# A change to a kernel

A Trainium2 kernel in raw Bass. Each change is traced through the code before it is run; then its result is given, and at the end why.

## The inputs

From the reference program:

~~~python
kernel_name = 'mk_hybrid_d1_jaxref_r8_17b80a'
~~~

The reference program's inputs, by name, type and shape:

~~~text
L0_attn_a_x: float32 [8, 256, 128]
L0_attn_a_norm_w: float32 [128]
L0_attn_a_norm_b: float32 [128]
L0_attn_a_W_in: float32 [512, 128]
L0_attn_a_conv_w: float32 [256, 4]
L0_attn_a_conv_b: float32 [256]
L0_attn_a_W_dt: float32 [256, 256]
L0_attn_a_b_dt: float32 [256]
L0_attn_a_W_B: float32 [16, 256]
L0_attn_a_W_C: float32 [16, 256]
L0_attn_a_D: float32 [256]
L0_attn_a_A_log: float32 [256, 16]
L0_attn_a_W_out: float32 [128, 256]
L0_attn_b_W_attn: float32 [128, 384]
L0_attn_b_b_attn: float32 [384]
L0_attn_b_W_proj: float32 [128, 128]
L0_attn_b_b_proj: float32 [128]
L0_ffn_Wr1: float32 [128, 32]
L0_ffn_br1: float32 [32]
L0_ffn_Wr2: float32 [32, 8]
L0_ffn_br2: float32 [8]
L0_ffn_Ws1: float32 [128, 512]
L0_ffn_bs1: float32 [512]
L0_ffn_Ws2: float32 [512, 128]
L0_ffn_bs2: float32 [128]
L0_ffn_We1: float32 [8, 128, 512]
L0_ffn_be1: float32 [8, 512]
L0_ffn_We2: float32 [8, 512, 128]
L0_ffn_be2: float32 [8, 128]
~~~

## The kernel

This version passes the check below. Parts that the changes do not touch are left out, as marked.

~~~python
from contextlib import ExitStack
import math
import concourse.bass as bass
from concourse import mybir
P = 128
F32 = mybir.dt.float32
BF16 = mybir.dt.bfloat16
U32 = mybir.dt.uint32
ALU = mybir.AluOpType
ACT = mybir.ActivationFunctionType
AX_X = mybir.AxisListType.X
def hybrid_block_kernel(nc, t, out):
    B, S, C = t["L0_attn_a_x"].shape
    T = B * S
    NT = T // P
    NCH, CT = 4, NT // 4
    CW = CT * P
    BPC = CW // S
    DI, NS = t["L0_attn_a_A_log"].shape
    KC = t["L0_attn_a_conv_w"].shape[1]
    NE, _, FI = t["L0_ffn_We1"].shape
    NI = FI // P
    RH = t["L0_ffn_Wr1"].shape[1]
    NH, HD = 16, C // 16
    NG, GH = 4, 4
    QT = S // P
    EPS = 1e-5
    assert C == P and DI == 2 * P and BPC == 2 and QT == 2 and NG * GH == NH
    with ExitStack() as ctx:
        def sb(name, shape, dt=F32):
            return ctx.enter_context(nc.sbuf_tensor(name, shape, dt))
        def sem(name):
            return ctx.enter_context(nc.semaphore(name))
        bank = [ctx.enter_context(nc.psum_tensor(f"bank{i}", [P, 512], F32)) for i in range(8)]
        X = sb("X", [P, NT, C])
        D = sb("D", [P, NT, C])
        U = sb("U", [P, NT, C])
# ... lines 38 to 40 left out
        ident = sb("ident", [P, P])
# ... lines 42 to 44 left out
        stage = sb("stage", [P, 2, CT, C])
        xnT = sb("xnT", [P, 2, CW])
# ... lines 47 to 49 left out
        st_r = sb("st_r", [P, NT])
# ... lines 51 to 81 left out
        NB, UB = -(-((2 * T + NE * (P - 1)) // P) // 4) * 4, 4
# ... lines 83 to 113 left out
        more = w_nat[:, 768:896].rearrange("p (e n) -> p e n", e=NE)
# ... lines 115 to 140 left out
        wat = sb("wat", [P, 3 * C])
        ra = arena[:, 8192:8320].rearrange("p (h i) -> p h i", h=2 * NH)
        rb = arena[:, 8320:8448].rearrange("p (h i) -> p h i", h=2 * NH)
        wqk = sb("wqk", [P, 2 * NH, 32])
        bat = arena[0:1, 9888:9888 + 2 * C]
        rope = arena[:, 10144:10400].rearrange("p (q h i) -> p q h i", q=2, h=2 * NH)
        bra = arena[0:1, 8448:8576].rearrange("p (h i) -> p h i", h=2 * NH)
        brb = arena[0:1, 8576:8704].rearrange("p (h i) -> p h i", h=2 * NH)
# ... lines 149 to 152 left out
        bqk = sb("bqk", [P, 2 * NG])
        bv = sb("bv", [P, C])
        bpj = sb("bpj", [P, C])
        wpj = sb("wpj", [P, C])
        qblk = arena[:, 0:8192].rearrange("p (s g j t) -> p s g j t", s=2, g=NG, j=GH)
        PR = arena[:, 8192:8192 + 3072].rearrange("p (s n) -> p s n", s=2)
        PT = arena[:, 11264:11264 + 3072].rearrange("p (s n) -> p s n", s=2)
        kT = arena[:, 14336:16384].rearrange("p (s g t) -> p s g t", s=2, g=NG)
        va = U[:].rearrange("p n c -> p (n c)").rearrange("p (s q h d) -> p s q h d", s=2, q=QT, h=NH)
        ngm = sb("ngm", [P, 2, QT, GH])
        conv_f = conv[:].rearrange("p s h t -> p (s h t)")
        oT = conv_f[:, 0:2 * S].rearrange("p (s t) -> p s t", s=2)
        rden = sb("rden", [P, 2, QT, GH])
        yat = conv_f[:, 2 * S:4 * S].rearrange("p (s q h d) -> p s q h d", s=2, q=QT, h=NH)
        yT = conv_f[:, 4 * S:6 * S].rearrange("p (s t) -> p s t", s=2)
        ld_x = sem("ld_x")
        ld_a = sem("ld_a")
        ld_f = sem("ld_f")
        ld_b = sem("ld_b")
        n_ld = {"x": 0, "a": 0, "f": 0, "b": 0}
        st_hole = sem("st_hole")
        st_zero = sem("st_zero")
        st_wbc = sem("st_wbc")
        st_tr = sem("st_tr")
        st_cp = sem("st_cp")
        st_const = sem("st_const")
        st_A = sem("st_A")
        st_rope = sem("st_rope")
# ... lines 181 to 187 stand in the diff
            return bass.ds(c * n, n)
        def bcast(ap, n):
            return ap.unsqueeze(ap.ndim).broadcast_to(list(ap.shape) + [n])
        act_steps = sem("act_steps")
        pool_steps = sem("pool_steps")
        def apart(engine, steps=act_steps):
            engine.sem_inc(steps, 1)
        LN = {k: {q: sem(f"{k}_{q}") for q in ("m", "c", "q", "v", "s", "r")} for k in ("ln0", "ln1", "lnf0", "lnb", "lnf1")}
        def ln_vector(v, k, src, dst):
            s = LN[k]
            nc.vector.tensor_reduce(st_sum[:], src, AX_X, ALU.add).then_inc(s["m"], 1)
            v.wait_ge(s["m"], 1)
            nc.vector.tensor_scalar(st_mean[:], st_sum[:], 1.0 / C, None, ALU.mult).then_inc(s["m"], 1)
            v.wait_ge(s["m"], 2)
            nc.vector.tensor_tensor(dst, src, bcast(st_mean[:], C), ALU.subtract).then_inc(s["c"], 1)
            v.wait_ge(s["q"], 1)
            nc.vector.tensor_reduce(st_sum[:], SQ[:].rearrange("p (n c) -> p n c", c=C), AX_X,
                                    ALU.add).then_inc(s["v"], 1)
            v.wait_ge(s["s"], 1)
            nc.vector.reciprocal(st_r[:], st_sd[:]).then_inc(s["r"], 1)
            v.wait_ge(s["r"], 1)
        def ln_scalar(a, k, src):
# ... lines 210 to 213 left out
            nc.scalar.activation(st_sd[:], st_sum[:], ACT.Sqrt, bias=eps_t[:, 0:1], scale=1.0 / C).then_inc(s["s"], 1)
        eps_t = sb("eps_t", [P, 1])
        one_t = sb("one_t", [P, 1])
        m1_st, m1_tr, m1_xn, m1_xz, m1_xe, m1_ze, m1_cd, m1_cv, m1_xc = (
            sem("m1_" + q) for q in ("st", "tr", "xn", "xz", "xe", "ze", "cd", "cv", "xc"))
        m2_mm, m2_ab, m2_ex, m2_re, m2_hi, m2_r, m2_md, m2_st, m2_ln = (
            sem("m2_" + q) for q in ("mm", "ab", "ex", "re", "hi", "r", "md", "st", "ln"))
        m3_dt, m3_dx, m3_a, m3_bb, m3_cb, m3_cs, m3_b, m3_sc, m3_hc, m3_ns, m3_ya, m3_y, m3_o, m3_x = (
            sem("m3_" + q) for q in ("dt", "dx", "a", "bb", "cb", "cs", "b", "sc", "hc", "ns", "ya", "y", "o", "x"))
        FS = {q: sem(f"f_{q}") for q in (
            "st", "tr", "xt", "r1", "r1s", "lg", "g", "ge", "ga", "mk", "pf", "ix", "eb", "py", "pd", "sc",
            "l1", "h", "l2", "x", "ld0", "ld1", "ld2", "ld3", "bt", "bx", "wc", "b1", "bh", "b2", "by", "bd", "so0", "so1", "so2", "so3", "dn")}
# ... lines 226 to 233 stand in the diff
                    step(i, j)
            for j in range(UB):
                step(NB // UB - 1, j)
        def exists(i, j):
            return j < UB or not isinstance(i, int)
        XB, RB = (0, 1, 6, 7), (2, 3, 4, 2)
        def ffn_scalar(a, k, ln):
            f = FS
            ln_scalar(a, ln, D)
            for c in range(NCH):
                a.wait_ge(f["tr"], c + 1 + k * RUN["tr"])
                nc.scalar.activation(xT[:, cols(c)], bank[XB[c]][:], ACT.Copy).then_inc(f["xt"], 1)
            a.wait_ge(f["st"], NCH + k * RUN["st"])
            for q in range(2):
                nc.scalar.activation(pay[:, q, :, 0:C], D[:], ACT.Copy).then_inc(f["py"], 1)
            a.wait_ge(f["ge"], 1 + k * RUN["ge"])
            nc.scalar.activation(gex[:], gex[:], ACT.Exp).then_inc(f["ga"], 1)
            a.wait_ge(f["ge"], 2 + k * RUN["ge"])
            nc.scalar.activation(wk[:, 1, :], wk[:, 0, :], ACT.Exp, scale=1.0 / 2).then_inc(f["ga"], 1)
            with a.Fori(0, NCH // 2) as i:
                for s in range(2):
                    c = 2 * i + s
                    a.wait_ge(f["l2"], c + 1 + k * RUN["l2"])
                    for b in range(NI):
                        a.wait_ge(f["l1"], c * NI + b + 1 + k * RUN["l1"])
                        nc.scalar.activation(hsT[s][:, b, :], bank[b][:], ACT.Silu,
                                             bias=b1s[:, b:b + 1]).then_inc(f["h"], 1)
            def x_out(i, j):
                a.wait_ge(f["bt"], i * UB + j + 1 + UB + k * RUN["bt"])
                nc.scalar.activation(xbT[:, j % UB, :], bank[j % 2][:, 0:P], ACT.Copy).then_inc(f["bx"], 1)
            def hidden(i, j):
                a.wait_ge(f["wc"], i * UB + j + 1 + k * RUN["wc"])
                a.wait_ge(f["b1"], i * UB + j + 1 + k * RUN["b1"])
                for b in range(NI):
                    last = nc.scalar.activation(hbT[:, j % UB, b, :], bank[2 + j % 2][:, b * P:(b + 1) * P], ACT.Silu,
                                                bias=wst[j % UB][:, FI + b:FI + b + 1])
                last.then_inc(f["bh"], 1)
            def step(i, j):
                if exists(i, j + 2):
                    x_out(i, j + 2)
                if exists(i, j + 1):
                    hidden(i, j + 1)
            x_out(0, 0)
            x_out(0, 1)
            hidden(0, 0)
            each_block(a, step)
        def ffn_pool(p, k):
# ... lines 281 to 289 left out
            for n in range(NT):
                for q in range(2):
                    nc.gpsimd.indirect_dma_start(slots[k], bass.IndirectOffsetOnAxis(ap=slot[:, q, n:n + 1], axis=0),
                                                 pay[:, q, n, :], None).then_inc(f["sc"], 16)
            with p.Fori(0, NB // UB) as i:
# ... lines 295 to 301 left out
        def ffn_sync(sp, k):
            f = FS
            sp.wait_ge(f["sc"], 16 * 2 * NT + k * RUN["sc"])
            with sp.Fori(0, NB // UB) as i:
                for u in range(UB):
                    n = i * UB + u
                    sp.wait_ge(f["bt"], n + 1 + k * RUN["bt"])
                    sp.wait_ge(f["bd"], n + 1 + k * RUN["bd"])
                    sp.dma_start(xrow[:, u, :], slots[k][bass.ds(n * P, P), :]).then_inc(f[f"ld{u}"], 16)
            for u in range(UB):
                sp.wait_ge(f[f"so{u}"], 16 * (NB // UB) + 16 + k * RUN["so"])
            yv = results.rearrange("(q n p) c -> p q n c", q=2, p=P)
            for c in range(NCH):
                for q in range(2):
                    sp.dma_start(yin[:, q, c * CT:(c + 1) * CT, :],
                                 yv[:, q, c * CT:(c + 1) * CT, :]).then_inc(f[f"ld{c}"], 16)
        def ffn_vector(v, k, ln):
            f = FS
            ln_vector(v, ln, X[:], D[:])
            for c in range(NCH):
                nc.vector.tensor_tensor(D[:, c * CT:(c + 1) * CT, :], D[:, c * CT:(c + 1) * CT, :],
                                        bcast(st_r[:, c * CT:(c + 1) * CT], C), ALU.mult).then_inc(f["st"], 1)
# ... lines 324 to 413 left out
            def step(i, j):
                if exists(i, j + 1):
                    where(i, j + 1)
                result(i, j)
                if exists(i, j + UB - 1):
                    weights(i, j + UB - 1)
# ... lines 420 to 427 left out
            for c in range(NCH):
                v.wait_ge(f[f"ld{c}"], (k + 1) * RUN["ld"])
                for q in range(2):
                    for n in range(c * CT, (c + 1) * CT):
                        if q:
                            v.wait_ge(f["dn"], n + c * CT + 1 + k * RUN["dn"])
                        nc.vector.scalar_tensor_tensor(out=X[:, n, :], in0=yin[:, q, n, :], scalar=wk[:, 3 - q, n:n + 1],
                                                       in1=X[:, n, :], op0=ALU.mult, op1=ALU.add).then_inc(f["dn"], 1)
            v.wait_ge(f["dn"], 2 * NT + k * RUN["dn"])
            assert g[0] == (k + 1) * RUN["g"]
        def ffn_tensor(pe, k):
            f = FS
            for c in range(NCH):
                pe.wait_ge(f["st"], c + 1 + k * RUN["st"])
                for n in range(CT):
                    last = nc.tensor.transpose(bank[XB[c]][:, n * P:(n + 1) * P], D[:, c * CT + n, :], ident[:])
                last.then_inc(f["tr"], 1)
# ... lines 445 to 469 left out
            def shared2(c):
                pe.wait_ge(f["h"], c * NI + NI + NI + k * RUN["h"])
                pe.wait_ge(f["x"], c + 1 + k * RUN["x"])
                for n in range(CT):
# ... lines 474 to 488 left out
            def turn(i, j):
                pe.wait_ge(f[f"ld{j % UB}"], 16 * (i + j // UB + 1) + k * RUN["ld"])
                pe.wait_ge(f["bx"], i * UB + j + 1 + k * RUN["bx"])
                nc.tensor.transpose(bank[j % 2][:, 0:P], xrow[:, j % UB, 0:C], ident[:]).then_inc(f["bt"], 1)
# ... lines 493 to 508 left out
                                            start=(b == 0), stop=(b == NI - 1))
                last.then_inc(f["b2"], 1)
            def step(i, j):
                if exists(i, j + 2):
                    turn(i, j + 2)
                if exists(i, j + 1):
                    layer1(i, j + 1)
                layer2(i, j)
            turn(0, 0)
# ... lines 518 to 530 stand in the diff
        def probsT(g, kt):
# ... lines 532 to 591 stand in the diff
                nc.vector.reciprocal(rden[:, g % 2, :, :], o[:, :, :, HD]).then_inc(f["rd"], 1)
# ... lines 593 to 664 stand in the diff
                        last = nc.tensor.matmul(bank[6][32 * j:32 * j + 32, kt * P:S], va[:, s, kt, GH * g + j, :],
                                                probsT(g, kt)[:, j, :], start=(kt == 0), stop=(kt == QT - 1),
                                                tile_position=(0, 32 * j), skip_group_check=True)
# ... lines 668 to 735 stand in the diff
            xv = t["L0_attn_a_x"].rearrange("b (q p) c -> p (b q) c", p=P)
            for c in range(NCH):
                sp.dma_start(X[:, c * CT:(c + 1) * CT, :], xv[:, c * CT:(c + 1) * CT, :]).then_inc(ld_x, 16)
            def load(key, s, dst, src, **how):
                sp.dma_start(dst, src, **how).then_inc(s, 16)
                n_ld[key] += 16
            def rows(v):
                return v.rearrange("(a n) -> a n", a=1)
            def column(dst, v, h=1):
                load("a", ld_a, dst, v.rearrange("(h p) -> p h", h=h), allow_slow_non_contiguous=True)
            load("a", ld_a, ident[:], t["c_ident"])
# ... lines 747 to 757 left out
            sp.wait_ge(st_wbc, 1)
# ... lines 759 to 761 left out
            load("b", ld_b, wat[:], t["L0_attn_b_W_attn"])
            load("b", ld_b, rope, t["c_rope"].partition_broadcast(P))
            load("b", ld_b, bat, rows(t["L0_attn_b_b_attn"])[:, 0:2 * C])
            load("b", ld_b, bv[:], t["L0_attn_b_b_attn"][2 * C:3 * C].partition_broadcast(P))
            load("b", ld_b, bpj[:], t["L0_attn_b_b_proj"].partition_broadcast(P))
            load("b", ld_b, wpj[:], t["L0_attn_b_W_proj"])
# ... lines 768 to 780 left out
            load("f", ld_f, br1[:], t["L0_ffn_br1"].rearrange("(p a) -> p a", a=1))
            load("f", ld_f, br2[:], t["L0_ffn_br2"].partition_broadcast(P))
            load("f", ld_f, iota[:], t["c_iota"].partition_broadcast(P))
            load("f", ld_f, iotaP[:], t["c_iotaP"].partition_broadcast(P))
            load("f", ld_f, fresh[:], t["c_fresh"].partition_broadcast(P))
            load("f", ld_f, dest[:], t["c_dest"])
            load("f", ld_f, tri[:], t["c_tri"])
            ffn_sync(sp, 0)
            ffn_sync(sp, 1)
# ... lines 790 to 797 stand in the diff
            pool.sem_inc(m3_hc, 4)
            nc.gpsimd.memset(hole[:, 0:C], 0.0).then_inc(st_hole, 1)
            nc.gpsimd.memset(hole[:, C:SW], float(4 * T)).then_inc(st_hole, 1)
            pool.wait_ge(st_hole, 2)
            half = NB // 2
            for u in range(UB):
                nc.gpsimd.dma_start(slots[u // 2].rearrange("(n p) w -> p n w", p=P)[:, u % 2 * half:(u % 2 + 1) * half, :],
                                    hole[:].unsqueeze(1).broadcast_to([P, half, SW])).then_inc(FS[f"so{u}"], 16)
            nc.gpsimd.memset(wbc_n, 0.0).then_inc(st_wbc, 1)
# ... lines 807 to 811 left out
            nc.gpsimd.memset(wqk[:], 0.0).then_inc(st_zero, 1)
# ... lines 813 to 816 left out
            nc.gpsimd.tensor_copy(identb[:], ident[:]).then_inc(st_const, 1)
            nc.gpsimd.tensor_copy(sel[:], sel_f).then_inc(st_const, 1)
            pool.wait_ge(ld_b, LOADED_B)
            nc.gpsimd.tensor_copy(cmask[:].rearrange("p (j k) -> p j k", k=P),
                                  cmask_f.unsqueeze(1).broadcast_to([P, 512 // P, P])).then_inc(st_const, 1)
            pool.wait_ge(ld_b, LOADED_B)
            n = 0
            for w, wa, wb, o in ((wat[:, 0:2 * C], ra, rb, wqk[:, :, 0:HD]),
                                 (bat, bra, brb, bqk_r[:, :, 0:HD])):
                p = w.shape[0]
                pair = w.rearrange("p (h i two) -> p h i two", h=2 * NH, two=2)
                turned = o.rearrange("p h (i two) -> p h i two", two=2)
                cos, sin = rope[0:p, 0, :, :], rope[0:p, 1, :, :]
                for first, second, op in ((0, 1, ALU.subtract), (1, 0, ALU.add)):
                    nc.gpsimd.tensor_tensor(wa, pair[:, :, :, first], cos, ALU.mult).then_inc(st_rope, 1)
                    nc.gpsimd.tensor_tensor(wb, pair[:, :, :, second], sin, ALU.mult).then_inc(st_rope, 1)
                    n += 2
                    pool.wait_ge(st_rope, n)
                    nc.gpsimd.tensor_tensor(turned[:, :, :, first], wa, wb, op).then_inc(st_rope, 1)
                    n += 1
                    pool.wait_ge(st_rope, n)
            with pool.Fori(0, NCH) as c:
                for n in range(NS):
                    pool.wait_ge(m3_cs, c * NS + n + 1 + 2)
                    for h in range(2):
                        k = 2 * n + h
                        pool.wait_ge(m3_sc, c * 2 * NS + k + 1 + NR)
                        nc.gpsimd.tensor_tensor(hst[:, k % NR, :], hst[:, k % NR, :], Csb[:, n % 2, :],
                                                ALU.mult).then_inc(m3_hc, 1)
            pool.wait_ge(m3_x, 2 * NCH)
            nc.gpsimd.memset(arena[:, 0:8192], 0.0).then_inc(st_qz, 1)
            nc.gpsimd.memset(va, 0.0).then_inc(st_qz, 1)
            pool.wait_ge(st_qz, 2)
            nc.gpsimd.memset(va[:, :, :, :, HD:HD + 1], 1.0).then_inc(st_qz, 1)
            ffn_pool(pool, 0)
            ffn_pool(pool, 1)
        @block.scalar
        def _(act):
            act.sem_inc(m1_xe, 4)
            act.sem_inc(m1_ze, 2)
            act.sem_inc(m1_xc, 4)
            act.sem_inc(m2_ab, 4)
            act.sem_inc(m2_hi, 2)
            act.sem_inc(m3_cs, 2)
# ... lines 861 to 867 stand in the diff
            ln_scalar(act, "ln1", D)
            act.wait_ge(ld_a, LOADED_A)
            with act.Fori(0, NCH // 2) as i:
                for s in range(2):
                    c = 2 * i + s
                    act.wait_ge(m1_tr, c + 1 + 2)
                    nc.scalar.activation(xnT[:, s, :], bank[6 + s][:], ACT.Identity, bias=nb[:, 0:1],
                                         scale=nw[:, 0:1]).then_inc(m1_xn, 1)
                    act.wait_ge(m1_cv, 2 * c + 2)
                    for h in range(2):
                        act.wait_ge(m1_xz, 4 * c + h + 1)
                        nc.scalar.activation(xpad[:, s, h, :, KC - 1:KC - 1 + S],
                                             bank[2 * s + h][:].rearrange("p (b t) -> p b t", b=BPC),
                                             ACT.Copy).then_inc(m1_xe, 1)
# ... lines 882 to 891 left out
            nc.scalar.activation(Am[:], Am[:], ACT.Exp).then_inc(st_A, 1)
            with act.Fori(0, NCH // 2) as i:
                for s in range(2):
                    c = 2 * i + s
                    for h in range(2):
                        act.wait_ge(m2_mm, 3 * c + h + 1)
                        apart(act)
                        nc.scalar.activation(dt_[:, h, cols(c)], bank[2 * s + h][:], ACT.Abs,
                                             bias=bdt[:, h:h + 1]).then_inc(m2_ab, 1)
                    act.wait_ge(m2_mm, 3 * c + 3)
                    apart(act)
                    nc.scalar.activation(BCs[:, cols(c)], bank[4 + s][:], ACT.Copy).then_inc(m2_hi, 1)
                    for h in range(2):
                        act.wait_ge(m2_ab, 2 * c + h + 1 + 4)
                        apart(act)
                        nc.scalar.activation(dt_[:, h, cols(c)], dt_[:, h, cols(c)], ACT.Exp,
                                             scale=-1.0).then_inc(m2_ex, 1)
            act.wait_ge(m2_ex, 2 * NCH)
            for h in range(2):
                nc.scalar.activation(dt_[:, h, :], dt_[:, h, :], ACT.Ln, bias=one_t[:, 0:1]).then_inc(m2_ln, 1)
            with act.Fori(0, NCH) as c:
                act.wait_ge(st_A, 2)
                for n in range(NS):
                    act.wait_ge(m3_cb, c * NS + n + 1)
                    act.wait_ge(m3_hc, c * 2 * NS + 2 * n + 2)
                    nc.scalar.activation(Csb[:, n % 2, :], bank[2 + n % 2][:], ACT.Copy).then_inc(m3_cs, 1)
                    for h in range(2):
# ... lines 919 to 922 left out
                        nc.scalar.activation(decay[:, k % NR, :, 1:S],
                                             dt_[:, h, cols(c)].rearrange("p (b t) -> p b t", b=BPC)[:, :, 1:S],
                                             ACT.Exp, scale=Am[:, h, n:n + 1]).then_inc(m3_a, 1)
# ... lines 926 to 928 left out
        @block.vector
        def _(v):
            v.sem_inc(m1_cv, 4)
            v.sem_inc(m2_re, 4)
            v.sem_inc(m2_r, 2)
            v.sem_inc(m3_sc, NR)
            v.sem_inc(m3_b, 4)
            v.sem_inc(m3_ya, 2)
# ... lines 937 to 944 stand in the diff
            v.wait_ge(LN["ln0"]["r"], 2)
            ln_vector(v, "ln1", U[:], D[:])
            for n, dst in enumerate((winT[:].rearrange("p a b -> p (a b)"), wdtT[:].rearrange("p a b c -> p (a b c)"),
                                     wboT[:].rearrange("p a b -> p (a b)"))):
                v.wait_ge(st_tr, n + 1)
                nc.vector.tensor_copy(dst, bank[n][:, 0:dst.shape[1]]).then_inc(st_cp, 1)
            v.wait_ge(ld_a, LOADED_A)
            with v.Fori(0, NCH // 2) as i:
                for s in range(2):
                    c = 2 * i + s
                    v.wait_ge(m1_tr, c + 1)
                    nc.vector.tensor_tensor(stage[:, s, :, :], D[:, chunk(c), :], bcast(st_r[:, chunk(c)], C),
                                            ALU.mult).then_inc(m1_st, 1)
                for s in range(2):
                    c = 2 * i + s
                    for k in range(KC):
                        for h in range(2):
                            src = xpad[:, s, h, :, k:k + S]
                            dst = conv[:, s, h, :].rearrange("p (b t) -> p b t", b=BPC)
                            if k == 0:
                                v.wait_ge(m1_xe, 2 * c + h + 1 + 4)
                                v.wait_ge(m1_xc, 2 * c + h + 1)
                                nc.vector.tensor_scalar(dst, src, cw[:, h, 0:1], cb[:, h:h + 1], ALU.mult,
                                                        ALU.add).then_inc(m1_cd, 1)
                                continue
                            v.wait_ge(m1_cd, c * (2 * KC - 2) + 2 * k + h - 1)
                            last = nc.vector.scalar_tensor_tensor(out=dst, in0=src, scalar=cw[:, h, k:k + 1], in1=dst,
                                                                  op0=ALU.mult, op1=ALU.add)
# ... lines 973 to 978 left out
            nc.vector.tensor_copy(bqk[:], bank[6][:, 0:2 * NG]).then_inc(st_bqc, 1)
            v.wait_ge(st_A, 1)
            nc.vector.tensor_scalar(Am[:], Am[:], -1.0, None, ALU.mult).then_inc(st_A, 1)
            with v.Fori(0, NCH // 2) as i:
                for s in range(2):
                    c = 2 * i + s
                    for h in range(2):
                        v.wait_ge(m2_ab, 2 * c + h + 1 + 4)
                        nc.vector.tensor_scalar(dtx[:, h, cols(c)], bank[2 * s + h][:], bdt[:, h:h + 1], 0.0, ALU.add,
# ... lines 988 to 997 left out
            with v.Fori(0, NCH) as c:
                for h in range(2):
                    v.wait_ge(m2_ln, h + 1)
                    nc.vector.tensor_tensor(dt_[:, h, cols(c)], dt_[:, h, cols(c)], dtx[:, h, cols(c)], ALU.add)\
                        .then_inc(m3_dt, 1)
                for h in range(2):
                    v.wait_ge(m3_dt, 2 * c + h + 1)
                    nc.vector.tensor_tensor(dtx[:, h, cols(c)], dt_[:, h, cols(c)], xc[:, h, cols(c)], ALU.mult)\
# ... lines 1006 to 1015 left out
                for k in range(2 * NS):
# ... lines 1017 to 1021 left out
                    nc.vector.tensor_tensor_scan(hst[:, k % NR, :], decay[:, k % NR, :, :].rearrange("p b t -> p (b t)"),
                                                 inp[:, k % NR, :], 0.0, ALU.mult, ALU.add).then_inc(m3_sc, 1)
                for h in range(2):
                    v.wait_ge(m3_ns, c * 2 * NS + 2 * NS - 1 + h + NR)
                    nc.vector.scalar_tensor_tensor(out=ybuf[:, h, :], in0=xc[:, h, cols(c)], scalar=Dv[:, h:h + 1],
                                                   in1=bank[4 + h][:], op0=ALU.mult, op1=ALU.add).then_inc(m3_ya, 1)
# ... lines 1028 to 1032 left out
                nc.vector.tensor_tensor(U[:, chunk(c), :], bank[6][:].rearrange("p (n c) -> p n c", c=C),
                                        U[:, chunk(c), :], ALU.add).then_inc(m3_x, 1)
# ... lines 1035 to 1043 left out
        def _(pe):
# ... lines 1045 to 1051 left out
            pe.sem_inc(AS["ot"], 2)
# ... lines 1053 to 1068 left out
            with pe.Fori(0, NCH // 2) as i:
# ... lines 1070 to 1075 left out
                for s in range(2):
                    c = 2 * i + s
                    pe.wait_ge(m1_xn, c + 1)
                    for e in range(4):
                        if e < 2:
                            dst = bank[2 * s + e]
                            pe.wait_ge(m1_xe, 2 * c + e + 1)
                        else:
                            dst = bank[4 + e - 2]
# ... lines 1085 to 1149 left out
def _constants():
    import numpy as np
    P, NS, NE, NH, HD = 128, 16, 8, 16, 8
# ... lines 1153 to 1183 left out
~~~

## The check

Each version is built for the chip and then run in the instruction-level simulator with its race detector on. The run must end, and the outputs must be finite and agree with the reference within bounds. A version can fail by a data race, a semaphore race, a deadlock, NaN or inf, wrong values, a read of memory that it has not written, or a refusal by the build. The simulator fills memory that was never written with NaN and refuses most reads of bytes that still belong to an earlier tile. The race detector takes semaphore waits and drains, with what follows from them, as order. Queue order serves between TensorE's matmuls and transposes, except in the row-tile case below; on another engine it does not order a compute instruction's write after an earlier compute instruction's read, whatever the distance. It also counts as data races, when nothing orders them, two engines on one PSUM bank and 32-partition quadrant, reads included; two matmuls from different row tiles of one tiling mode into one bank and quadrant; and two Pool instructions in which different Q7 cores both read or both write the same 16 partitions, the cores being counted from each operand's start partition. A wait on an engine's compute instruction covers its earlier compute instructions. Most reads of SBUF or PSUM bytes last written under another tensor's name are refused, padding included.

## Change 1, to the kernel above

~~~diff
--- before.py
+++ after.py
@@ -181,7 +181,7 @@
         st_bq = sem("st_bq")
         st_bqc = sem("st_bqc")
         st_qz = sem("st_qz")
-        s_out = sem("s_out")
+        out_done = sem("out_done")
         def chunk(c, n=CT):
             return bass.ds(c * n, n)
         def cols(c, n=CW):
@@ -226,8 +226,8 @@
         RUN = dict(st=NCH, tr=NCH, xt=NCH, r1=NCH, r1s=NCH, lg=NCH, g=2 * NT + 26, ge=2, ga=2, mk=1, pf=2, ix=1, eb=1,
                    py=2, pd=2, sc=16 * 2 * NT, l1=NCH * NI, h=NCH * NI, l2=NCH, x=NCH + 1, ld=16 * (NB // UB + 2), bt=NB, bx=NB, wc=NB,
                    b1=NB, bh=NB, b2=NB, by=NB, bd=NB, so=16 * NB // UB, dn=2 * NT)
-        AS = {q: sem(f"a_{q}") for q in ("st", "tr", "ln", "q", "k", "v", "ve", "s", "m", "se", "t", "te", "o", "oe",
-                                         "ot", "rd", "y", "yt", "ye", "p", "x", "xb")}
+        AS = {q: sem(f"a_{q}") for q in ("st", "tr", "q", "k", "v", "s", "m", "sa", "sv", "t", "ta", "tv", "o", "oe",
+                                         "ot", "rd", "y", "yt", "p", "xb")}
         def each_block(engine, step):
             with engine.Fori(0, NB // UB - 1) as i:
                 for j in range(UB):
@@ -518,13 +518,42 @@
             turn(0, 1)
             layer1(0, 0)
             each_block(pe, step)
-        KU = QU = NG // 2
-        SU, TU = KU + 3 * NG, QU + 3 * NG
+        SQ0, SK0 = 6, 8
+        TX, TV, TY, TP = 3, 7, 14, 15
         HQ = [(0, 0, GH), (1, 0, GH // 2), (1, GH // 2, GH // 2)]
-        def s_bank(s, u):
-            return bank[(SU * s + u) % 4]
-        def t_bank(u):
-            return bank[4 + u % 2]
+        def s_unit(g, r):
+            return (0, 3 * (g - 2) + r) if g >= 2 else (-1, 10 + 3 * g + r)
+        def t_unit(g, r):
+            return (0, 4, 8, 11)[g] + r
+        def owners(units, dve):
+            n, outs = {"v": 0, "a": 0}, []
+            for u in range(units):
+                who = "v" if u in dve else "a"
+                n[who] += 1
+                outs.append((who, n[who]))
+            return outs, n
+        S_OUT, S_N = owners(16, (SQ0, SQ0 + 1))
+        T_OUT, T_N = owners(16, (0, 1, 4, 5, TV, 8, 9, 11, 12, TP))
+        CREDIT = {"sa": S_N["a"] - 8, "ta": T_N["a"] - 1, "tv": T_N["v"] - 1}
+        def s_out(b, u):
+            who, n = S_OUT[u]
+            return AS["s" + who], (b + 1) * S_N[who] + n
+        def t_out(b, u):
+            who, n = T_OUT[u]
+            return AS["t" + who], (b + 1) * T_N[who] + n
+        def s_free(b, u):
+            return s_out(b, u - 4) if u >= 4 else s_out(b - 1, u + 12)
+        def t_free(b, u):
+            return t_out(b, u - 2) if u >= 2 else t_out(b - 1, u + 14)
+        def exps_done(b, g):
+            step, u = s_unit(g, 2)
+            return s_out(b + step, u)
+        def each_batch(engine, step):
+            with engine.Fori(0, B // 2 - 1) as i:
+                for s in range(2):
+                    step(2 * i + s, s, True)
+            step(B - 2, 0, True)
+            step(B - 1, 1, False)
         def probs(s, g, qt):
             kw = (qt + 1) * P
             return PR[:, g % 2, GH * P * qt:GH * P * qt + GH * kw].rearrange("p (j k) -> p j k", k=kw)
@@ -532,60 +561,102 @@
             qw = S - kt * P
             at = 0 if kt == 0 else GH * S
             return PT[:, g % 2, at:at + GH * qw].rearrange("p (j q) -> p j q", q=qw)
+        def pt_part(g, r):
+            return (probsT(g, 0)[:, :, 0:P], probsT(g, 0)[:, :, P:S], probsT(g, 1))[r]
         def attention_scalar(a):
             f = AS
             ln_scalar(a, "lnb", D)
-            def exps(b, s, g):
+            def exps(b, g):
                 a.wait_ge(f["t"], b * 3 * NG + 3 * g + 3)
                 for r, (qt, j0, nj) in enumerate(HQ):
                     a.wait_ge(f["m"], b * 3 * NG + 3 * g + r + 1)
                     kw = (qt + 1) * P
                     for j in range(nj):
-                        last = nc.scalar.activation(probs(s, g, qt)[:, j0 + j, :],
-                                                    s_bank(s, KU + 3 * g + r)[:, j * kw:(j + 1) * kw], ACT.Exp,
+                        last = nc.scalar.activation(probs(0, g, qt)[:, j0 + j, :],
+                                                    bank[s_unit(g, r)[1] % 4][:, j * kw:(j + 1) * kw], ACT.Exp,
                                                     bias=ngm[:, g % 2, qt, j0 + j:j0 + j + 1])
-                    last.then_inc(f["se"], 1)
-            def o_out(b, s, g):
+                    last.then_inc(f["sa"], 1)
+            def pt_out(b, g):
+                a.wait_ge(f["o"], b * NG + g + 1)
+                a.wait_ge(f["t"], b * 3 * NG + 3 * g + 3 + 6)
+                nc.scalar.activation(pt_part(g, 2), bank[4 + t_unit(g, 2) % 2][:].rearrange("p (j q) -> p j q", q=P),
+                                     ACT.Copy).then_inc(f["ta"], 1)
+            def o_out(b, g):
                 a.wait_ge(f["ot"], b * NG + g + 1)
                 a.wait_ge(f["o"], b * NG + g + 1 + 2)
                 nc.scalar.activation(oT[:, g % 2, :], bank[6][:, 0:S], ACT.Copy).then_inc(f["oe"], 1)
-            with a.Fori(0, B // 2) as i:
-                for s in range(2):
-                    b = 2 * i + s
-                    a.wait_ge(f["tr"], b + 1)
-                    nc.scalar.activation(xnT[:, s, 0:S], bank[7][:, 0:S], ACT.Copy).then_inc(f["ln"], 1)
-                    for u in range(KU):
-                        a.wait_ge(f["k"], b * KU + u + 1)
-                        for w in range(2):
-                            g = 2 * u + w
-                            last = nc.scalar.activation(kT[:, s, g, :], s_bank(s, u)[:, w * S:(w + 1) * S],
-                                                        ACT.Identity, bias=bqk[:, NG + g:NG + g + 1])
-                        last.then_inc(f["se"], 1)
-                    exps(b, s, 0)
-                    exps(b, s, 1)
-                    exps(b, s, 2)
-                    o_out(b, s, 0)
-                    exps(b, s, 3)
-                    for g in range(1, NG):
-                        o_out(b, s, g)
-                    a.wait_ge(f["yt"], b + 1)
-                    nc.scalar.activation(yT[:, s, :], bank[7][:, 0:S], ACT.Copy).then_inc(f["ye"], 1)
+            def x_out(b, s):
+                a.wait_ge(f["tr"], b + 1)
+                nc.scalar.activation(xnT[:, s, 0:S], bank[4 + TX % 2][:, 0:S], ACT.Copy).then_inc(f["ta"], 1)
+            def k_out(b, s):
+                for u in range(NG // 2):
+                    a.wait_ge(f["k"], b * (NG // 2) + u + 1)
+                    for w in range(2):
+                        g = 2 * u + w
+                        last = nc.scalar.activation(kT[:, s, g, :], bank[(SK0 + u) % 4][:, w * S:(w + 1) * S],
+                                                    ACT.Identity, bias=bqk[:, NG + g:NG + g + 1])
+                    last.then_inc(f["sa"], 1)
+            def step(b, s, more):
+                exps(b, 1)
+                pt_out(b, 0)
+                if more:
+                    x_out(b + 1, 1 - s)
+                exps(b, 2)
+                o_out(b, 0)
+                pt_out(b, 1)
+                exps(b, 3)
+                o_out(b, 1)
+                pt_out(b, 2)
+                o_out(b, 2)
+                if more:
+                    k_out(b + 1, 1 - s)
+                pt_out(b, 3)
+                o_out(b, 3)
+                if more:
+                    exps(b + 1, 0)
+                a.wait_ge(f["yt"], b + 1)
+                nc.scalar.activation(yT[:, s, :], bank[4 + TY % 2][:, 0:S], ACT.Copy).then_inc(f["ta"], 1)
+            x_out(0, 0)
+            k_out(0, 0)
+            exps(0, 0)
+            each_batch(a, step)
         def attention_vector(v):
             f = AS
             ln_vector(v, "lnb", X[:], D[:])
-            def maxima(b, s, g):
-                v.wait_ge(f["se"], b * SU + 3 * g + 3)
+            def rows_out(b, s):
+                nc.vector.tensor_tensor(stage[:, s, 0:QT, :], D[:, chunk(b, QT), :], bcast(st_r[:, chunk(b, QT)], C),
+                                        ALU.mult).then_inc(f["st"], 1)
+            def maxima(b, g):
+                step, u = s_unit(g, 2)
+                v.wait_ge(*exps_done(b if g >= 2 else b - 1, (g - 2) % NG))
                 for r, (qt, j0, nj) in enumerate(HQ):
                     v.wait_ge(f["s"], b * 3 * NG + 3 * g + r + 1)
-                    sc = s_bank(s, KU + 3 * g + r)[:].rearrange("p (j k) -> p j k", j=nj)
+                    sc = bank[s_unit(g, r)[1] % 4][:].rearrange("p (j k) -> p j k", j=nj)
                     nc.vector.tensor_reduce(ngm[:, g % 2, qt, j0:j0 + nj], sc, AX_X, ALU.max,
                                             negate=True).then_inc(f["m"], 1)
-            def pt_out(b, s, g):
+            def pt_out(b, g):
                 v.wait_ge(f["o"], b * NG + g + 1)
-                for r, dst in enumerate((probsT(g, 0)[:, :, 0:P], probsT(g, 0)[:, :, P:S], probsT(g, 1))):
+                for r in range(2):
                     v.wait_ge(f["t"], b * 3 * NG + 3 * g + r + 1 + 6)
-                    nc.vector.tensor_copy(dst, t_bank(QU + 3 * g + r)[:].rearrange("p (j q) -> p j q", q=P))\
-                        .then_inc(f["te"], 1)
+                    nc.vector.tensor_copy(pt_part(g, r),
+                                          bank[4 + t_unit(g, r) % 2][:].rearrange("p (j q) -> p j q", q=P))\
+                        .then_inc(f["tv"], 1)
+            def q_out(b, s):
+                for u in range(NG // 2):
+                    v.wait_ge(f["q"], b * (NG // 2) + u + 1)
+                    for j in range(GH):
+                        r = slice(32 * j, 32 * j + 32)
+                        last = nc.vector.tensor_tensor(
+                            qblk[r, s, 2 * u:2 * u + 2, j, :],
+                            bank[(SQ0 + u) % 4][r, :].rearrange("p (w t) -> p w t", w=2),
+                            bcast(bqk[r, 2 * u:2 * u + 2], S), ALU.add)
+                    last.then_inc(f["sv"], 1)
+            def v_out(b, s):
+                v.wait_ge(f["v"], b + 1)
+                nc.vector.tensor_tensor(
+                    va[:, s, :, :, 0:HD], bank[4 + TV % 2][:, 0:S].rearrange("p (q h d) -> p q h d", q=QT, h=NH),
+                    bv[:].rearrange("p (h d) -> p h d", h=NH).unsqueeze(1).broadcast_to([P, QT, NH, HD]),
+                    ALU.add).then_inc(f["tv"], 1)
             def norm(b, s, g):
                 v.wait_ge(f["ot"], b * NG + g + 1 + 2)
                 o = bank[7][:, (g % 2) * S:(g % 2 + 1) * S].rearrange("p (qt j d) -> p qt j d", qt=QT, j=GH)
@@ -593,72 +664,71 @@
                 v.wait_ge(f["rd"], b * NG + g + 1)
                 nc.vector.tensor_tensor(yat[:, s, :, GH * g:GH * (g + 1), :], o[:, :, :, 0:HD],
                                         bcast(rden[:, g % 2, :, :], HD), ALU.mult).then_inc(f["y"], 1)
-            with v.Fori(0, B // 2) as i:
-                for s in range(2):
-                    b = 2 * i + s
-                    nc.vector.tensor_tensor(stage[:, s, 0:QT, :], D[:, chunk(b, QT), :], bcast(st_r[:, chunk(b, QT)], C),
-                                            ALU.mult).then_inc(f["st"], 1)
-                for s in range(2):
-                    b = 2 * i + s
-                    for u in range(QU):
-                        v.wait_ge(f["q"], b * QU + u + 1)
-                        for j in range(GH):
-                            r = slice(32 * j, 32 * j + 32)
-                            last = nc.vector.tensor_tensor(
-                                qblk[r, s, 2 * u:2 * u + 2, j, :], t_bank(u)[r, :].rearrange("p (w t) -> p w t", w=2),
-                                bcast(bqk[r, 2 * u:2 * u + 2], S), ALU.add)
-                        last.then_inc(f["te"], 1)
-                    v.wait_ge(f["v"], b + 1)
-                    nc.vector.tensor_tensor(
-                        va[:, s, :, :, 0:HD], bank[6][:, 0:S].rearrange("p (q h d) -> p q h d", q=QT, h=NH),
-                        bv[:].rearrange("p (h d) -> p h d", h=NH).unsqueeze(1).broadcast_to([P, QT, NH, HD]),
-                        ALU.add).then_inc(f["ve"], 1)
-                    maxima(b, s, 0)
-                    maxima(b, s, 1)
-                    pt_out(b, s, 0)
-                    maxima(b, s, 2)
-                    pt_out(b, s, 1)
-                    maxima(b, s, 3)
-                    norm(b, s, 0)
-                    pt_out(b, s, 2)
-                    norm(b, s, 1)
-                    pt_out(b, s, 3)
-                    norm(b, s, 2)
-                    norm(b, s, 3)
-                    v.wait_ge(f["p"], b + 1)
-                    xb = X[:, chunk(b, QT), :]
-                    nc.vector.tensor_tensor(xb, bank[7][:, S:2 * S].rearrange("p (q c) -> p q c", q=QT), xb,
-                                            ALU.add).then_inc(f["x"], 1)
-                    v.wait_ge(f["x"], b + 1 + 1)
-                    nc.vector.tensor_tensor(xb, xb, bpj[:].unsqueeze(1).broadcast_to([P, QT, C]),
-                                            ALU.add).then_inc(f["xb"], 1)
+            def step(b, s, more):
+                pt_out(b, 0)
+                maxima(b, 2)
+                pt_out(b, 1)
+                maxima(b, 3)
+                norm(b, s, 0)
+                if more:
+                    v_out(b + 1, 1 - s)
+                pt_out(b, 2)
+                if more:
+                    q_out(b + 1, 1 - s)
+                norm(b, s, 1)
+                pt_out(b, 3)
+                norm(b, s, 2)
+                if more:
+                    maxima(b + 1, 0)
+                norm(b, s, 3)
+                if more:
+                    maxima(b + 1, 1)
+                if more and not (isinstance(b, int) and b + 2 >= B):
+                    rows_out(b + 2, s)
+                v.wait_ge(f["p"], b + 1)
+                xb = X[:, chunk(b, QT), :]
+                nc.vector.tensor_tensor(xb, bank[4 + TP % 2][:, 0:S].rearrange("p (q c) -> p q c", q=QT), xb,
+                                        ALU.add).then_inc(f["tv"], 1)
+                v.wait_ge(*t_out(b, TP))
+                nc.vector.tensor_tensor(xb, xb, bpj[:].unsqueeze(1).broadcast_to([P, QT, C]),
+                                        ALU.add).then_inc(f["xb"], 1)
+            rows_out(0, 0)
+            rows_out(1, 1)
+            q_out(0, 0)
+            v_out(0, 0)
+            maxima(0, 0)
+            maxima(0, 1)
+            each_batch(v, step)
             v.wait_ge(f["xb"], B)
         def attention_tensor(pe):
             f = AS
             def scores(b, s, g):
                 for r, (qt, j0, nj) in enumerate(HQ):
-                    u = KU + 3 * g + r
+                    step, u = s_unit(g, r)
                     kw = (qt + 1) * P
-                    pe.wait_ge(f["se"], b * SU + u + 1)
+                    if g == 0 and r == 0:
+                        pe.wait_ge(*s_out(b - 1, SQ0 + 1))
+                        pe.wait_ge(f["sa"], ((b - 1) + 1) * S_N["a"] + S_OUT[SK0 + 1][1])
+                    pe.wait_ge(*s_free(b + step, u))
                     for j in range(nj):
-                        nc.tensor.matmul(s_bank(s, u)[:, j * kw:(j + 1) * kw], qblk[:, s, g, j0 + j, qt * P:(qt + 1) * P],
+                        nc.tensor.matmul(bank[u % 4][:, j * kw:(j + 1) * kw], qblk[:, s, g, j0 + j, qt * P:(qt + 1) * P],
                                          kT[:, s, g, 0:kw], start=(j == 0), stop=False)
-                    diag = s_bank(s, u)[:].rearrange("p (j k) -> p j k", j=nj)[:, :, qt * P:(qt + 1) * P]
+                    diag = bank[u % 4][:].rearrange("p (j k) -> p j k", j=nj)[:, :, qt * P:(qt + 1) * P]
                     nc.tensor.matmul(diag, identb[:], cmask[:, 0:nj * P].rearrange("p (j k) -> p j k", j=nj),
                                      start=False, stop=True).then_inc(f["s"], 1)
             def transposes(b, s, g):
                 for r, (qt, kt) in enumerate(((0, 0), (1, 0), (1, 1))):
                     if r < 2:
-                        pe.wait_ge(f["se"], b * SU + KU + 3 * g + (1, 3)[r] + 4)
-                    pe.wait_ge(f["te"], b * TU + QU + 3 * g + r + 1)
+                        step, u = s_unit(g, (0, 2)[r])
+                        pe.wait_ge(*s_out(b + step, u))
+                    pe.wait_ge(*t_free(b, t_unit(g, r)))
                     for j in range(GH):
-                        last = nc.tensor.transpose(t_bank(QU + 3 * g + r)[:, j * P:(j + 1) * P],
+                        last = nc.tensor.transpose(bank[4 + t_unit(g, r) % 2][:, j * P:(j + 1) * P],
                                                    probs(s, g, qt)[:, j, kt * P:(kt + 1) * P], ident[:])
                     last.then_inc(f["t"], 1)
             def pv(b, s, g):
-                pe.wait_ge(f["te"], b * TU + QU + 3 * g + 3 + 2)
-                if g == 0:
-                    pe.wait_ge(f["ve"], b + 1)
+                pe.wait_ge(*t_out(b, t_unit(g, 1)))
+                pe.wait_ge(*t_out(b, t_unit(g, 2)))
                 pe.wait_ge(f["oe"], b * NG + g + 1)
                 for kt in range(QT):
                     for j in range(GH):
@@ -668,68 +738,80 @@
                 last.then_inc(f["o"], 1)
             def o_transposes(b, s, g):
                 pe.wait_ge(f["oe"], b * NG + g + 1 + 1)
-                if g > 0:
-                    pe.wait_ge(f["y"], b * NG + g)
+                pe.wait_ge(f["y"], b * NG + g + 1)
                 for qt in range(QT):
                     at = (g % 2) * S + qt * P
                     last = nc.tensor.transpose(bank[7][:, at:at + P], oT[:, g % 2, qt * P:(qt + 1) * P], ident[:])
                 last.then_inc(f["ot"], 1)
-            with pe.Fori(0, B // 2) as i:
-                for s in range(2):
-                    b = 2 * i + s
-                    pe.wait_ge(f["st"], b + 1)
-                    pe.wait_ge(f["x"], b + 1)
-                    for q in range(QT):
-                        last = nc.tensor.transpose(bank[7][:, q * P:(q + 1) * P], stage[:, s, q, :], ident[:])
-                    last.then_inc(f["tr"], 1)
-                    pe.wait_ge(f["ln"], b + 1)
-                    for u in range(QU):
-                        pe.wait_ge(f["te"], b * TU + u + 1)
-                        for w in range(2):
-                            last = nc.tensor.matmul(t_bank(u)[:, w * S:(w + 1) * S],
-                                                    wqk[:, GH * (2 * u + w):GH * (2 * u + w + 1), :],
-                                                    xnT[:, s, 0:S], start=True, stop=True)
-                        last.then_inc(f["q"], 1)
-                    for u in range(KU):
-                        pe.wait_ge(f["se"], b * SU + u + 1)
-                        for w in range(2):
-                            h0 = NH + GH * (2 * u + w)
-                            last = nc.tensor.matmul(s_bank(s, u)[:, w * S:(w + 1) * S], wqk[:, h0:h0 + GH, :],
-                                                    xnT[:, s, 0:S], start=True, stop=True)
-                        last.then_inc(f["k"], 1)
-                    pe.wait_ge(f["oe"], b * NG + 1)
-                    for q in range(QT):
-                        last = nc.tensor.matmul(bank[6][:, q * P:(q + 1) * P], xnT[:, s, q * P:(q + 1) * P],
-                                                wat[:, 2 * C:3 * C], start=True, stop=True)
-                    last.then_inc(f["v"], 1)
-                    pe.wait_ge(f["te"], b * TU + QU + 2)
-                    pe.wait_ge(f["se"], b * SU + KU + 4)
-                    scores(b, s, 0)
-                    scores(b, s, 1)
-                    transposes(b, s, 0)
-                    scores(b, s, 2)
-                    pv(b, s, 0)
-                    transposes(b, s, 1)
-                    scores(b, s, 3)
-                    o_transposes(b, s, 0)
-                    pv(b, s, 1)
-                    transposes(b, s, 2)
-                    o_transposes(b, s, 1)
-                    pv(b, s, 2)
-                    transposes(b, s, 3)
-                    o_transposes(b, s, 2)
-                    pv(b, s, 3)
-                    o_transposes(b, s, 3)
-                    pe.wait_ge(f["y"], b * NG + NG)
-                    for q in range(QT):
-                        last = nc.tensor.transpose(bank[7][:, q * P:(q + 1) * P],
-                                                   yat[:, s, q, :, :].rearrange("p h d -> p (h d)"), ident[:])
-                    last.then_inc(f["yt"], 1)
-                    pe.wait_ge(f["ye"], b + 1)
-                    for q in range(QT):
-                        last = nc.tensor.matmul(bank[7][:, S + q * P:S + (q + 1) * P], yT[:, s, q * P:(q + 1) * P],
-                                                wpj[:], start=True, stop=True)
-                    last.then_inc(f["p"], 1)
+            def x_transposes(b, s, first=False):
+                pe.wait_ge(f["st"], b + 1)
+                if not first:
+                    pe.wait_ge(*t_free(b - 1, TX))
+                for q in range(QT):
+                    last = nc.tensor.transpose(bank[4 + TX % 2][:, q * P:(q + 1) * P], stage[:, s, q, :], ident[:])
+                last.then_inc(f["tr"], 1)
+            def project(b, s, u0, what, first_head, first=False):
+                for u in range(NG // 2):
+                    if not first:
+                        pe.wait_ge(*s_free(b - 1, u0 + u))
+                    for w in range(2):
+                        h0 = first_head + GH * (2 * u + w)
+                        last = nc.tensor.matmul(bank[(u0 + u) % 4][:, w * S:(w + 1) * S], wqk[:, h0:h0 + GH, :],
+                                                xnT[:, s, 0:S], start=True, stop=True)
+                    last.then_inc(what, 1)
+            def values(b, s, first=False):
+                pe.wait_ge(f["ta"], T_N["a"] if first else t_out(b - 1, TX)[1])
+                if not first:
+                    pe.wait_ge(*t_free(b - 1, TV))
+                for q in range(QT):
+                    last = nc.tensor.matmul(bank[4 + TV % 2][:, q * P:(q + 1) * P], xnT[:, s, q * P:(q + 1) * P],
+                                            wat[:, 2 * C:3 * C], start=True, stop=True)
+                last.then_inc(f["v"], 1)
+            def step(b, s, more):
+                transposes(b, s, 0)
+                scores(b, s, 2)
+                if more:
+                    x_transposes(b + 1, 1 - s)
+                pv(b, s, 0)
+                transposes(b, s, 1)
+                scores(b, s, 3)
+                o_transposes(b, s, 0)
+                pv(b, s, 1)
+                if more:
+                    values(b + 1, 1 - s)
+                transposes(b, s, 2)
+                if more:
+                    project(b + 1, 1 - s, SQ0, f["q"], 0)
+                o_transposes(b, s, 1)
+                pv(b, s, 2)
+                if more:
+                    project(b + 1, 1 - s, SK0, f["k"], NH)
+                transposes(b, s, 3)
+                o_transposes(b, s, 2)
+                pv(b, s, 3)
+                if more:
+                    scores(b + 1, 1 - s, 0)
+                o_transposes(b, s, 3)
+                if more:
+                    scores(b + 1, 1 - s, 1)
+                pe.wait_ge(f["y"], b * NG + NG + 1)
+                pe.wait_ge(*t_free(b, TY))
+                for q in range(QT):
+                    last = nc.tensor.transpose(bank[4 + TY % 2][:, q * P:(q + 1) * P],
+                                               yat[:, s, q, :, :].rearrange("p h d -> p (h d)"), ident[:])
+                last.then_inc(f["yt"], 1)
+                pe.wait_ge(*t_out(b, TY))
+                for q in range(QT):
+                    last = nc.tensor.matmul(bank[4 + TP % 2][:, q * P:(q + 1) * P], yT[:, s, q * P:(q + 1) * P],
+                                            wpj[:], start=True, stop=True)
+                last.then_inc(f["p"], 1)
+            x_transposes(0, 0, first=True)
+            values(0, 0, first=True)
+            project(0, 0, SQ0, f["q"], 0, first=True)
+            project(0, 0, SK0, f["k"], NH, first=True)
+            scores(0, 0, 0)
+            scores(0, 0, 1)
+            each_batch(pe, step)
         block = ctx.enter_context(nc.Block())
         @block.sync
         def _(sp):
@@ -790,8 +872,8 @@
             ov = out.rearrange("b (q p) c -> p (b q) c", p=P)
             for c in range(NCH):
                 sp.wait_ge(FS["dn"], 2 * (c + 1) * CT + RUN["dn"])
-                sp.dma_start(ov[:, c * CT:(c + 1) * CT, :], X[:, c * CT:(c + 1) * CT, :]).then_inc(s_out, 16)
-            sp.wait_ge(s_out, 16 * NCH)
+                sp.dma_start(ov[:, c * CT:(c + 1) * CT, :], X[:, c * CT:(c + 1) * CT, :]).then_inc(out_done, 16)
+            sp.wait_ge(out_done, 16 * NCH)
         LOADED_A, LOADED_F, LOADED_B = n_ld["a"], n_ld["f"], n_ld["b"]
         @block.gpsimd
         def _(pool):
@@ -861,7 +943,8 @@
             act.sem_inc(FS["h"], NI)
             act.sem_inc(FS["bx"], 2)
             act.sem_inc(FS["bh"], 2)
-            act.sem_inc(AS["se"], 4)
+            act.sem_inc(AS["sa"], CREDIT["sa"])
+            act.sem_inc(AS["ta"], CREDIT["ta"])
             act.sem_inc(AS["oe"], 1)
             act.wait_ge(st_zero, 8)
             ln_scalar(act, "ln0", U)
@@ -937,8 +1020,8 @@
             v.sem_inc(FS["x"], 2)
             v.sem_inc(FS["by"], UB)
             v.sem_inc(FS["bd"], UB)
-            v.sem_inc(AS["te"], 2)
-            v.sem_inc(AS["x"], 1)
+            v.sem_inc(AS["tv"], CREDIT["tv"])
+            v.sem_inc(AS["y"], 1)
             v.wait_ge(ld_x, 16 * NCH)
             ln_vector(v, "ln0", X[:], U[:])
             nc.vector.tensor_tensor(U[:], U[:], bcast(st_r[:], C), ALU.mult).then_inc(LN["ln0"]["r"], 1)
~~~

### Trace

1. Hunks in order.
- `s_out` semaphore becomes `out_done`, and the name `s_out` becomes a function.
- `AS` drops ln, ve, se, te, ye, x and adds sa, sv, ta, tv.
- Unit tables: scores, Q and K rotate over banks 0-3 as 16 units. Transposes and X, V, Y, P rotate over banks 4-5 as 16 units. Helpers `owners`, `s_out`, `t_out`, `s_free`, `t_free`, `each_batch` are added.
- attention_scalar: software pipelined; ACT also takes the third PT part, x, k and yT.
- attention_vector: pipelined; takes PT parts 0-1, q, v and the projection add.
- attention_tensor: pipelined; X, V, Y and P move from banks 6/7 to banks 4/5.
- Output store: semaphore renamed.
- Credits: `sa`, `ta` on ACT; `tv`, `y` on DVE.

2. Does the rename shadow anything? The store uses `.then_inc(out_done, 16)` and `sp.wait_ge(out_done, 16 * NCH)`. Both printed uses follow the new name.

3. Tables by hand. `owners(16, (6, 7))`: v has units 6,7 as 1,2; a has units 0-5 as 1-6 and 8-15 as 7-14. So S_N is a=14, v=2, and the `sa` credit is 6. For `T_OUT`, DVE has 0,1,4,5,7,8,9,11,12,15 (10 units). ACT has 2,3,6,10,13,14 as 1,2,3,4,5,6. Credits: ta = 5, tv = 9. B follows from `BPC == 2` and four chunks: B = 8.

4. Prologue. PE `x_transposes(0, 0, first=True)` waits st 1 and writes bank 5. ACT `x_out(0, 0)` brings ta from 5 to 6. `values(..., first=True)` waits ta 6, which closes its overwrite of bank 5. `v_out` brings tv from 9 to 10. Q units 6,7 give sv 1,2; K units 8,9 give sa 7,8, the credit being 6. `scores(0,0,0)` unit 10 at b=-1 waits `s_out(-1, 7)` = sv 2 and sa 0 + 8, then `s_free(-1,10)` = s_out(-1,6) = sv 1. All are met. `exps(0,0)` gives sa 9-11.

5. First step, b=0. PE `transposes(0,0,0)`: unit 0 waits t_out(-1,14) = ta 6, met; unit 1 waits t_out(-1,15) = tv 10, met; unit 2 waits t_out(0,0) = tv 11, from DVE `pt_out`. Scores g=2 units 0-2 wait s_out(-1,12..14) = sa 11-13, from exps(0,0) and exps(0,1). X unit 3 waits t_out(0,1) = tv 12. g=1: unit 4 waits t_out(0,2) = ta 7, unit 5 waits t_out(0,3) = ta 8, unit 6 waits tv 13. ACT makes ta 7 in `pt_out(0,0)` and ta 8 in `x_out(1,1)`. The step moves.

6. Are the shared buffers ordered in the pipelined steps?
- ngm: `maxima(b, 2)` waits exps_done(b,0) = s_out(b-1,12), the readers of the same half.
- PR: `exps` waits t at b*12+3g+3. With the credit of 6 that the `+ 6` waits imply, this is group g-2's transposes.
- PT: `pt_out` waits o at b*4+g+1 under credit 2, which is pv of g-2. `pv` waits unit 1 on tv (covers unit 0) and unit 2 on ta.
- Bank 7: `o_transposes` waits y >= b*4+g+1, and with `v.sem_inc(AS["y"], 1)` that means norm g-1 is complete, so PE does not write beside a DVE read.
- Bank 6: pv waits oe, g's predecessor copied out.
- xnT, kT, qblk, va: double-buffered by s. Each output waits a PE increment later than the previous readers of that slot.
- stage: `rows_out(b+2, s)` comes after v has waited q of b+1, issued on PE after the X transposes of b.

These orders rest on the semaphores, not on issue order of ACT or DVE.

7. Middle trip, b=3. The ta count at entry is 6 + 6*3 = 24. The step adds pt_out four times, x_out once and yT once, 6 in all. Unit 5's threshold is 4*6+2 = 26: pt_out(3,0) makes 25 and x_out(4) makes 26. Order on ACT matches the numbering 2,3,6,10,13,14. DVE's tv order: 0,1,4,5, v_out 7, then 8,9,11,12, then 15, matching 10 per batch.

8. Last trip. `each_batch` ends with `step(B - 1, 1, False)`, so b=7 and more is false. PE skips `x_transposes`, `values` and both `project` calls; ACT skips `x_out`; DVE skips `v_out`. Do the waits know this? `t_free(b, u)` is `t_out(b, u - 2)` whatever `more` is, with numbering fixed in T_OUT.
ta at entry is 6 + 6*7 = 48. PE `transposes(7,1,0)`: unit 0 waits t_out(6,14) = 7*6+6 = 48, met; unit 1 waits tv 80, met after the projection add of batch 6; unit 2 waits tv 81, made by DVE `pt_out`. ACT `pt_out(7,0)` makes ta 49. Scores g=2 and pv(7,0) can run.
`transposes(7,1,1)`: unit 4 waits t_out(7,2) = 8*6+1 = 49, met. Unit 5 waits t_out(7,3) = 8*6+2 = 50.

9. Who can make ta 50? Printed incrementers of `ta` are the credit, `x_out`, `pt_out` and the yT copy. `x_out` is guarded by `if more`. The next on ACT is `pt_out(7,1)`, which waits `f["t"]` at 7*12+3+3+6 = 96, the third t increment of g=1. PE issues that only after unit 5 has passed its wait. PE waits on ACT for ta 50, and ACT waits on PE for t 96. `ta` is a new name, so the left-out old lines cannot add to it. The t credit is left out, but the `+ 6` in the waits and the passing code's thresholds fix it at 6.

10. Could an earlier excess in ta cover the missing one? The count on entry is exactly 48: credit 5, prologue 1, and 7 steps of 6. Step 5's checks used the same exact counts. There is none.

11. The same gap sits on tv. Unit 9 in the last batch waits t_out(7,7), whose `v_out` is skipped. It lies behind the first block.

12. Weighing. Operands are legal: ACT and DVE read PSUM, writing SBUF, and matmuls write fp32 into one bank each. No conflict showed in the banks or the slots. The fault met first is the circular wait in batch 7: PE at unit 5 wants ta 50 while ACT holds at t 96. It occurs on every schedule, because it depends on counts and not on timing. The forecast is a hang in the last attention batch.

Verdict before the run: it deadlocks (chance of passing: 4 in 100).

### Result

The version deadlocked.

~~~text
DeadlockException: Deadlock detected!
simulate(): machine quiescent with 46 timeline(s) still parked — deadlock:
  core 0 I-181: parked on SemWait { wait: SyncWait { sync_type: semaphore, id: 195, ant_name: Some("f_sc"), wait_mode: sem_ge_imm, wait_value: Some(1024), wait_reg: None }, receive_overhead_ns: 0 }
  core 0 I-1944: parked on SemWait { wait: SyncWait { sync_type: semaphore, id: 226, ant_name: Some("a_t"), wait_mode: sem_ge_imm, wait_value: Some(96), wait_reg: None }, receive_overhead_ns: 8 }
  core 0 I-3752: parked on SemWait { wait: SyncWait { sync_type: semaphore, id: 226, ant_name: Some("a_t"), wait_mode: sem_ge_imm, wait_value: Some(95), wait_reg: None }, receive_overhead_ns: 7 }
  core 0 I-5883: parked on SemWait { wait: SyncWait { sync_type: semaphore, id: 227, ant_name: Some("a_ta"), wait_mode: sem_ge_imm, wait_value: Some(50), wait_reg: None }, receive_overhead_ns: 29 }
[cut]
~~~

## Trying a fix

Steps 8 and 9 found it: PE is parked on `a_ta` 50, ACT on `a_t` 96, and DVE's `pt_out(7, 1)` on `a_t` 95. The skipped `x_out` owes unit 3's count; the skipped `v_out` of step 11 owes unit 7's. Each owner must supply it, in order.

~~~diff
--- before.py
+++ after.py
@@ -602,4 +602,7 @@
                 if more:
                     x_out(b + 1, 1 - s)
+                else:
+                    a.wait_ge(*t_out(b, TX - 1))
+                    a.sem_inc(f["ta"], 1)
                 exps(b, 2)
                 o_out(b, 0)
@@ -673,4 +676,7 @@
                 if more:
                     v_out(b + 1, 1 - s)
+                else:
+                    v.wait_ge(*t_out(b, TV - 2))
+                    v.sem_inc(f["tv"], 1)
                 pt_out(b, 2)
                 if more:
~~~

ACT waits `ta` 49 and then makes 50; DVE waits `tv` 84 and then makes 85, so neither added count can stand in for an unfinished copy. Bank 5 is free at units 5 and 9, because `pv(7, 0)` and `pv(7, 1)` already waited for units 1 and 5. Later thresholds keep their numbering, and the score units skip nothing that is waited for. The risk is a race or a later fault that the hang hid. Chance of passing: 80 in 100.

The patched version passed the check.

The pass shows that supplying both counts removes the deadlock, and that the added waits bring no deadlock or race in the simulator; the patched version was not run on a chip. Neither hunk was run alone, so that each of the two counts was owed rests on the counting in the printed code. The patch cures the fault and keeps the pipelining. Its price is that ACT and DVE each wait once, in the last batch, for their own earlier copies. The printed score units show no further skipped count that is waited for.

## Why change 1 failed

The deciding rule comes from the code: a wait threshold must be reached by the increments that really run. Before the change, each batch ran all its units in its own trip, so no count was skipped. The page "Debugging Trainium Hangs" of the Trainium skill lists an unsatisfiable set of semaphore waits as a cause of hangs, so a chip would hang too (not run).

The trace in hindsight. Steps 8 and 9 decided it, and their numbers hold. Step 11 rightly finds the `tv` gap but points at an imprecise place. "Unit 9 in the last batch waits t_out(7,7)" is a wait for 85, and with only `ta` repaired unit 8's copy would make 85 from 84. The first wait left unmet would be `pv(7, 2)` on `t_out(7, 9)` = 87 with `tv` at 86 (not run). The line that gives the `t` credit is left out, and step 9 inferred its value of 6 from the printed waits; the parked 95 and 96 agree with it. The pass of the patched version supports step 6's buffer orders in the simulator only.

To carry over. When a loop is software pipelined and its last step skips work for the next batch, recount every shared semaphore through that last step: thresholds numbered by a fixed unit table still expect the skipped increments.
